# A change to a kernel

A Trainium2 kernel in raw Bass. Each change is traced through the code before it is run; then its result is given, and at the end why.

## The inputs

From the reference program:

~~~python
kernel_name = 'mk_gnn_resnorm_d2_gnn_r8_830ef0'
~~~

The reference program's inputs, by name, type and shape:

~~~text
x: float32 [6250, 64]
src: int32 [200000]
dst: int32 [200000]
edge_type_5: int32 [200000]
edge_weight: float32 [200000]
edge_weight_n2: float32 [200000]
L0_gnn_W0: float32 [5, 64, 64]
L0_gnn_Al0: float32 [5, 64, 64]
L0_gnn_Ar0: float32 [5, 64, 64]
L0_gnn_W1: float32 [5, 64, 64]
L0_gnn_Al1: float32 [5, 64, 64]
L0_gnn_Ar1: float32 [5, 64, 64]
L0_gnn_Wres: float32 [64, 64]
L0_gnn_bres: float32 [64]
L1_gnn_W: float32 [64, 64]
L1_gnn_b: float32 [64]
L1_gnn_deg_coeff: float32 [2]
L1_gnn_coeff_param: float32 [3]
L1_gnn_scale_param: float32 [1]
~~~

## The kernel

This version passes the check below. Parts that the changes do not touch are left out, as marked.

~~~python
from contextlib import ExitStack, contextmanager
import concourse.bass as bass
from concourse import mybir
F32 = mybir.dt.float32
I32 = mybir.dt.int32
ALU = mybir.AluOpType
ACT = mybir.ActivationFunctionType
AX = mybir.AxisListType
DVE, POOL, SP = mybir.EngineType.DVE, mybir.EngineType.Pool, mybir.EngineType.SP
P = 128
F = 64
T = 5
# ... lines 13 to 17 left out
NODES = 6250
NT = -(-NODES // P)
# ... lines 20 to 22 left out
ROWS = 112
JT = 14
ROWLEN = JT * P
ET = ROWS * JT
FULLROWS = EDGES // ROWLEN
TAIL = EDGES - FULLROWS * ROWLEN
PAD_SRC = NPAD - 1
PAD_DST = NODES - 1
WIN = 80
STRIP = P
TWIN = 8
GROUPS = ROWS // 2
# ... lines 35 to 40 stand in the diff
PAIRS = GROUPS // 2
BT = 8
NB = ET // BT
TAB = NPAD + P
CH = 7
NCH = NT // CH
A_IDX, A_W, A_BASE, A_REL, A_LO, A_KEY = range(6)
A_DST, A_SRC = A_REL, A_LO
NA = 6
TINY = 1e-30
def take(eng, sem, n=1):
    eng.wait_ge(sem, n).then_inc(sem, -n)
def build(nc, A, out):
    ctx = ExitStack()
    with ctx:
# ... lines 56 to 63 left out
        def scope():
# ... lines 65 to 67 left out
            sems = sorted(scopes.pop(), key=lambda s: s.num)
# ... lines 69 to 75 left out
                nc.release_semaphore(s)
        def sb(name, shape, dt=F32, c=ctx):
            return c.enter_context(nc.sbuf_tensor(name, shape, dt))
        def psum(name, shape, c=ctx):
            return c.enter_context(nc.psum_tensor(name, shape, F32))
        ident = sb("ident", [P, P])
# ... lines 82 to 88 stand in the diff
        w0 = sb("w0", [F, T * F + T * HEADS])
        w1 = sb("w1", [F, T * F + T + F])
        w2 = sb("w2", [F, F])
        bres = sb("bres", [P, F])
        b2 = sb("b2", [P, F])
        deg = sb("deg", [P, 2])
        coeff = sb("coeff", [P, 8])
        mom = sb("mom", [P, 4, NT])
        offs = sb("offs", [1, 2 * ROWS * 8], I32)
        firsts = sb("firsts", [1, 2 * ROWS], I32)
# ... lines 99 to 103 left out
        offs_d = nc.dram_tensor("offs_d", [ROWS, 16], I32)
        firsts_d = nc.dram_tensor("firsts_d", [ROWS, 2], I32)
# ... lines 106 to 108 left out
        with scope() as s1, nc.Block() as block:
            raw_s, raw_d, raw_t = (sb(n, [P, ROWLEN], I32, s1) for n in ("raw_s", "raw_d", "raw_t"))
            row = sb("row", [P, NA, ROWLEN], F32, s1)
# ... lines 112 to 114 left out
            off_f = sb("off_f", [P, 2, JT], F32, s1)
            off_i = sb("off_i", [P, 16], I32, s1)
            bad = sb("bad", [P, 8], F32, s1)
            turn = sb("turn", [P, 2, NA, P], F32, s1)
# ... lines 119 to 127 left out
            s_id, s_idm, s_off, s_offd, s_offl = (sem(n) for n in ("s_id", "s_idm", "s_off", "s_offd", "s_offl"))
# ... lines 129 to 136 left out
            def _(sp):
                sp.wait_ge(s_pad, 6)
                for dst, src in ((raw_s, A["src"]), (raw_d, A["dst"]), (raw_t, A["edge_type_5"]),
                                 (row[:, A_W, :], A["edge_weight"]), (row[:, A_BASE, :], A["edge_weight_n2"])):
                    sp.dma_start(dst[0:FULLROWS, :], src[0:FULLROWS * ROWLEN].rearrange("(p n) -> p n", n=ROWLEN)).then_inc(s_rows, 16)
                    sp.dma_start(dst[FULLROWS:ROWS, 0:TAIL], src[FULLROWS * ROWLEN:EDGES].rearrange("(p n) -> p n", p=1)).then_inc(s_rows, 16)
                full = (GROUPS - 1) * 2 * ROWLEN
                sp.dma_start(first[0:ROWS - 2, 1:2], A["dst"][0:full].rearrange("(g n) -> g n", n=2 * ROWLEN)[:, 0:1]
                             .rearrange("g (a o) -> g a o", a=1).to_broadcast([GROUPS - 1, 2, 1])).then_inc(s_first, 16)
                sp.dma_start(first[ROWS - 2:ROWS, 1:2], A["dst"][full:full + 1].partition_broadcast(2)).then_inc(s_first, 16)
# ... lines 147 to 149 left out
                sp.dma_start(offs_d.ap(), off_i[0:ROWS, :]).then_inc(s_offd, 16)
                sp.dma_start(firsts_d.ap(), first[0:ROWS, :]).then_inc(s_offd, 16)
                sp.wait_ge(s_offd, 32)
                sp.dma_start(offs[:, :], offs_d.ap().rearrange("(o r) k -> o (r k)", o=1)).then_inc(s_offl, 16)
                sp.dma_start(firsts[:, :], firsts_d.ap().rearrange("(o r) k -> o (r k)", o=1)).then_inc(s_offl, 16)
                sp.wait_ge(s_offl, 32)
                sp.wait_ge(s_x, 32)
            @block.gpsimd
            def _(pool):
# ... lines 159 to 170 stand in the diff
                                   pattern=[[-1, P]], channel_multiplier=1).then_inc(s_id, 1)
                pool.iota(iota_p[:, :], [[0, 1]], base=NPAD, channel_multiplier=1,
                          allow_small_or_imprecise_dtypes=True).then_inc(s_id, 1)
                pool.iota(iota_f[:, :], [[1, NT * TWIN]], base=0, channel_multiplier=0,
                          allow_small_or_imprecise_dtypes=True).then_inc(s_id, 1)
            @block.scalar
            def _(act):
# ... lines 178 to 189 left out
                for l in range(2):
                    act.wait_ge(s_wt, l + 1)
                    act.activation(wt[l][:, :, :], ps_w[l][0:F, 0:T * F].rearrange("k (t n) -> k t n", t=T), ACT.Copy).then_inc(s_wtc, 1)
# ... lines 193 to 198 left out
                act.activation(lg[0:ROWS, :], lg[0:ROWS, :], ACT.Exp, scale=-1.0).then_inc(a, 1)
                act.wait_ge(a, 4)
                act.activation(lg[0:ROWS, :], lg[0:ROWS, :], ACT.Ln, bias=1.0).then_inc(s_sp, 1)
                act.wait_ge(s_rowready, 1)
                for q in range(2):
                    act.sem_inc(s_turn_free[q], 1)
                with act.Fori(0, JT // 2) as i:
                    for q in range(2):
                        take(act, s_turn_free[q])
                        act.activation(turn[0:ROWS, q, :, :], row[0:ROWS, :, bass.ds(i * (2 * P) + q * P, P)], ACT.Copy).then_inc(s_turn_in[q], 1)
            @block.vector
            def _(dve):
# ... lines 211 to 217 left out
                dve.memset(raw_s[lo96:ROWS, :], PAD_SRC).then_inc(s_pad, 1)
                dve.memset(raw_d[lo96:ROWS, :], PAD_DST).then_inc(s_pad, 1)
                dve.memset(raw_t[lo96:ROWS, :], 0).then_inc(s_pad, 1)
                dve.memset(row[lo96:ROWS, A_W, :], 0.0).then_inc(s_pad, 1)
                dve.memset(row[lo96:ROWS, A_BASE, :], 0.0).then_inc(s_pad, 1)
# ... lines 223 to 226 left out
                dve.tensor_reduce(asum[1][:, :], al[1][:, :, :], AX.X, ALU.add).then_inc(s_asum, 1)
# ... lines 228 to 230 left out
                dve.scalar_tensor_tensor(csm[:, 4:5], cin[:, 3:4], -1.0, cin[:, 3:4], ALU.mult, ALU.max).then_inc(s_csm, 1)
# ... lines 232 to 242 left out
                R = slice(0, ROWS)
                base, rel, lo, key = (row[R, k, :] for k in (A_BASE, A_REL, A_LO, A_KEY))
                link(dve.tensor_scalar(z[R, :], base, deg[R, 0:1], deg[R, 1:2], ALU.mult, ALU.add))
                dve.scalar_tensor_tensor(lg[R, :], z[R, :], -1.0, z[R, :], ALU.mult, ALU.max).then_inc(s_z, 1)
# ... lines 247 to 249 left out
                link(dve.tensor_scalar(off_f[R, 1, :], off_f[R, 0, :], first_f[R, 1:2], None, ALU.add))
                link(dve.memset(off_i[:, :], 0))
                dve.tensor_copy(off_i[R, :].rearrange("p (b k) -> p b k", b=2)[:, :, 0:HT], off_f[R, 0, :].rearrange("p (b k) -> p b k", b=2)).then_inc(s_off, 1)
                dve.scalar_tensor_tensor(row[R, A_IDX, :], raw_s[R, :], float(T), raw_t[R, :], ALU.mult, ALU.add)
                dve.tensor_scalar(rel, raw_d[R, :], first_f[R, 0:1], None, ALU.subtract)
                dve.tensor_scalar(hi[R, :], raw_s[R, :], 7, None, ALU.arith_shift_right)
                link(dve.tensor_tensor(key.rearrange("p (j q) -> p j q", q=P), raw_d[R, :].rearrange("p (j q) -> p j q", q=P),
                                       off_f[R, 1, :].rearrange("p (j o) -> p j o", o=1).to_broadcast([ROWS, JT, P]), ALU.subtract))
                dve.tensor_reduce(bad[R, 0:1], rel, AX.X, ALU.max)
                dve.tensor_reduce(bad[R, 1:2], key, AX.X, ALU.max)
                dve.tensor_reduce(bad[R, 2:3], rel, AX.X, ALU.min)
                dve.tensor_reduce(bad[R, 3:4], key, AX.X, ALU.min)
                link(dve.tensor_reduce(bad[R, 4:5], off_f[R, 0, :], AX.X, ALU.min))
                dve.tensor_scalar(bad[R, 0:1], bad[R, 0:1], float(WIN - 1), None, ALU.is_gt)
                dve.tensor_scalar(bad[R, 1:2], bad[R, 1:2], float(TWIN - 1), None, ALU.is_gt)
                link(dve.tensor_scalar(bad[R, 2:5], bad[R, 2:5], 0.0, None, ALU.is_lt))
                dve.tensor_reduce(bad[R, 5:6], bad[R, 0:5], AX.X, ALU.add).then_inc(s_bad, 1)
                dve.scalar_tensor_tensor(lo, hi[R, :], float(-P), raw_s[R, :], ALU.mult, ALU.add)
                link(dve.scalar_tensor_tensor(key, hi[R, :], float(TWIN), key, ALU.mult, ALU.add))
                link(dve.tensor_tensor(base, raw_s[R, :], raw_d[R, :], ALU.not_equal))
                link(dve.tensor_tensor(base, base, row[R, A_W, :], ALU.mult))
                dve.wait_ge(s_sp, 1)
                link(dve.scalar_tensor_tensor(z[R, :], z[R, :], 0.0, lg[R, :], ALU.max, ALU.add))
                dve.tensor_tensor(base, base, z[R, :], ALU.mult).then_inc(s_rowready, 1)
# ... lines 274 to 277 left out
                dve.wait_ge(s_badsum, 1)
                link(dve.tensor_copy(flags[0:1, 0:1], ps_w[0][0:1, 0:1]))
                for q in range(2):
                    dve.sem_inc(s_turned_free[q], 1)
                with dve.Fori(0, JT // 2) as i:
                    for q in range(2):
# ... lines 284 to 290 stand in the diff
            def _(pe):
                pe.wait_ge(s_id, 4)
                pe.wait_ge(s_wts, 16 * 8)
                for l, w in enumerate((w0, w1)):
                    for t in range(T):
                        last = pe.transpose(ps_w[l][0:F, t * F:(t + 1) * F], w[:, t * F:(t + 1) * F], ident[0:F, 0:F])
# ... lines 297 to 306 left out
                pe.matmul(ps_w[0][0:1, 0:1], bad[0:ROWS, 5:6], ones[0:ROWS, :], start=True, stop=True).then_inc(s_badsum, 1)
                with pe.Fori(0, JT // 2) as i:
                    for q in range(2):
                        take(pe, s_turn_in[q])
                        take(pe, s_turned_free[q])
                        for k in range(NA):
                            at = k // 3 * 512 + k % 3 * ROWS
                            last = pe.transpose(ps_turn[q][:, at:at + ROWS], turn[0:ROWS, q, k, :], ident[0:ROWS, 0:ROWS])
                        last.then_inc(s_turned[q], 1)
        def table_phase(layer):
# ... lines 317 to 320 left out
            with scope() as s2, nc.Block() as block:
# ... lines 322 to 332 left out
                def _(dve):
                    with dve.Fori(0, NCH) as i:
                        dve.tensor_copy(stage[:, :].rearrange("p (c f) -> p c f", f=F), node_in[:, bass.ds(i * CH, CH), :]).then_inc(s_stage, 1)
                        take(dve, s_prod)
                        dve.sem_inc(s_h_free, 1)
                        att = prod[:, :, T * F:T * F + natt]
                        dve.scalar_tensor_tensor(lk[:, :, :], att, SLOPE, att, ALU.mult, ALU.max).then_inc(s_lk, 1)
# ... lines 340 to 353 left out
                def _(sp):
                    rows = tab_l[layer].ap().rearrange("(i p t) f -> p i (t f)", p=P, t=T)
                    with sp.Fori(0, NCH) as i:
                        take(sp, s_msg)
                        sp.sem_inc(s_next, 1)
                        sp.dma_start(rows[:, bass.ds(i * CH, CH), :], msg[:, bass.ds(i * CH, CH), :]).then_inc(s_out, 16)
# ... lines 360 to 372 left out
                def _(act):
                    act.sem_inc(s_h_free, 4)
                    act.sem_inc(s_next, 1)
                    with act.Fori(0, NCH) as i:
                        take(act, s_xt)
                        for k, n in ((0, 4), (1, CH - 4)):
                            last = act.activation(xt[:, k * 4 * P:(k * 4 + n) * P], ps_t[:, k, 0:n * P], ACT.Copy)
                        last.then_inc(s_xt_copied, 1)
                        take(act, s_next)
                        for c in range(CH):
                            take(act, s_h)
                            if layer:
                                act.activation(skip[:, bass.ds(i * CH + c, 1), :].rearrange("p c f -> p (c f)"), ps_h[c % 4][:, T * F + natt:ncol], ACT.Copy)
                            act.activation(prod[:, c, :], ps_h[c % 4][:, 0:T * F + natt], ACT.Copy).then_inc(s_prod if c == CH - 1 else s_h_free, 1)
                        take(act, s_lk)
                        act.activation(lk[:, :, :], lk[:, :, :], ACT.Sigmoid).then_inc(s_att, 1)
        def general_edges(n):
            with scope() as s5, nc.Block() as block:
# ... lines 391 to 398 left out
                def _(dve):
                    dve.memset(raw[0][96:ROWS, :], PAD_SRC).then_inc(s_pad, 1)
                    dve.memset(raw[1][96:ROWS, :], PAD_DST).then_inc(s_pad, 1)
                    dve.memset(zeros[:, :], 0.0).then_inc(s_z, 1)
                    dve.wait_ge(s_rows, 64)
                    dve.tensor_copy(rowf[0:ROWS, 0, :], raw[0][0:ROWS, :])
                    dve.tensor_copy(rowf[0:ROWS, 1, :], raw[1][0:ROWS, :]).then_inc(s_f, 1)
# ... lines 406 to 412 stand in the diff
                def _(act):
                    act.wait_ge(s_f, 1)
                    act.sem_inc(s_back, 1)
                    with act.Fori(0, JT) as i:
                        take(act, s_back)
                        act.activation(turn[0:ROWS, :, :], rowf[0:ROWS, :, bass.ds(i * P, P)], ACT.Copy).then_inc(s_in, 1)
                @block.tensor
                def _(pe):
                    with pe.Fori(0, JT) as i:
                        take(pe, s_in)
                        for k in range(2):
                            last = pe.transpose(ps[:, k * ROWS:(k + 1) * ROWS], turn[0:ROWS, k, :], ident[0:ROWS, 0:ROWS])
# ... lines 425 to 429 left out
                def _(sp):
                    sp.wait_ge(s_pad, 2)
                    for k, name in enumerate(("src", "dst")):
                        sp.dma_start(raw[k][0:FULLROWS, :], A[name][0:FULLROWS * ROWLEN].rearrange("(p n) -> p n", n=ROWLEN)).then_inc(s_rows, 16)
                        sp.dma_start(raw[k][FULLROWS:ROWS, 0:TAIL], A[name][FULLROWS * ROWLEN:EDGES].rearrange("(p n) -> p n", p=1)).then_inc(s_rows, 16)
# ... lines 435 to 438 left out
        def edge_phase(n, tabs, width, key, tables):
            ng = len(tabs)
            with scope() as s3, nc.Block() as block:
                idx = sb(f"idx{n}", [P, 2, ng, BT], I32, s3)
                keyf = sb(f"keyf{n}", [P, 2, BT], F32, s3)
                rows = sb(f"rows{n}", [P, 2, ng, BT, width], F32, s3)
# ... lines 445 to 452 left out
                ps_sum = psum(f"ps_sum{n}", [P, BT * F], s3)
                s_idx = [sem(f"s_idx{n}{q}") for q in range(2)]
                s_idx_free = [sem(f"s_idx_free{n}{q}") for q in range(2)]
                s_got = [sem(f"s_got{n}{q}", True) for q in range(2)]
                s_rows_free = [sem(f"s_rows_free{n}{q}") for q in range(2)]
                s_key, s_wm, s_sum = sem(f"s_key{n}"), sem(f"s_wm{n}"), sem(f"s_sum{n}")
# ... lines 459 to 464 left out
                def _(pool):
                    def gather(q, first=False):
# ... lines 467 to 469 left out
                        for g in range(ng):
                            for k in range(BT):
                                pool.indirect_dma_start(rows[:, q, g, k, :], None, tabs[g][0].ap(),
                                                        bass.IndirectOffsetOnAxis(ap=idx[:, q, g, k:k + 1], axis=0)).then_inc(s_got[q], 16)
                    def scatter(q, done=None):
                        take(pool, s_out)
                        for k in range(BT):
                            if done is not None:
                                pool.wait_ge(s_add[k], done).then_inc(s_out_free[1 - q], 1)
                            pool.indirect_dma_start(tables[k].ap(), bass.IndirectOffsetOnAxis(ap=sidx[:, q, k:k + 1], axis=0),
                                                    outm[:, q, k, :], None, compute_op=ALU.add).then_inc(s_add[k], 16)
# ... lines 481 to 495 left out
                def _(act):
                    for q in range(2):
                        act.sem_inc(s_idx_free[q], 1)
                    with act.Fori(0, NB // 2) as i:
                        for q in range(2):
# ... lines 501 to 503 left out
                            last.then_inc(s_idx[q], 1)
                            act.activation(keyf[:, q, :], edge[:, key, bass.ds(i * (2 * BT) + q * BT, BT)], ACT.Copy).then_inc(s_keyf, 1)
                @block.tensor
                def _(pe):
                    pe.sem_inc(s_key_free, 1)
                    with pe.Fori(0, NB // 2) as i:
                        for q in range(2):
# ... lines 511 to 515 left out
                            last.then_inc(s_key, 1)
# ... lines 517 to 521 left out
                def _(dve):
# ... lines 523 to 525 left out
                    for q in range(2):
                        dve.sem_inc(s_out_free[q], BT)
                    with dve.Fori(0, NB // 2) as i:
                        for q in range(2):
                            at = i * (2 * BT) + q * BT
# ... lines 531 to 533 left out
                            dve.sem_inc(s_key_free, 1)
# ... lines 535 to 542 left out
                            dve.wait_ge(s_got[q], i * (16 * BT * ng) + 16 * BT * ng).then_inc(s_idx_free[q], 1)
                            if n < 2:
                                wq = edge[:, A_W, bass.ds(at, BT)].rearrange("p (k o) -> p k o", o=1).to_broadcast([P, BT, F])
                                dve.tensor_tensor(wmsg[:, :, :], rows[:, q, 0, :, :], wq, ALU.mult).then_inc(s_wm, 1)
                            else:
                                link(dve.tensor_tensor(wmsg[:, :, :], rows[:, q, 0, :, 0:F], rows[:, q, 1, :, 0:F], ALU.mult))
                                link(dve.tensor_reduce(sc[:, 0, :], wmsg[:, :, :], AX.X, ALU.add))
                                link(dve.tensor_tensor(sc[:, 1, :], rows[:, q, 0, :, F], rows[:, q, 1, :, F], ALU.mult))
                                link(dve.tensor_scalar(sc[:, 1, :], sc[:, 1, :], EPS_SIM, None, ALU.max))
                                link(dve.reciprocal(sc[:, 2, :], sc[:, 1, :]))
                                link(dve.tensor_tensor(sc[:, 0, :], sc[:, 0, :], sc[:, 2, :], ALU.mult))
                                link(dve.tensor_scalar(sc[:, 3, :], sc[:, 0, :], 0.0, coeff[:, 0:1], ALU.max, ALU.mult))
                                link(dve.tensor_scalar(sc[:, 4, :], sc[:, 0, :], 0.0, coeff[:, 1:2], ALU.min, ALU.mult))
                                link(dve.tensor_tensor(sc[:, 3, :], sc[:, 3, :], sc[:, 4, :], ALU.add))
                                link(dve.tensor_tensor(sc[:, 5, :], sc[:, 3, :], edge[:, A_BASE, bass.ds(at, BT)], ALU.mult))
                                cq = sc[:, 5, :].rearrange("p (k o) -> p k o", o=1).to_broadcast([P, BT, F])
                                dve.tensor_tensor(wmsg[:, :, :], rows[:, q, 1, :, 0:F], cq, ALU.mult).then_inc(s_wm, 1)
                            take(dve, s_sum)
                            dve.sem_inc(s_rows_free[q], 1)
                            dve.tensor_copy(outm[:, q, :, :], ps_sum[:, :].rearrange("p (k f) -> p k f", k=BT)).then_inc(s_out, 1)
        def general_sums(n):
            with scope() as s6, nc.Block() as block:
# ... lines 565 to 573 left out
                def _(dve):
                    for k in range(BT):
                        dve.wait_ge(s_load[k % 2], 16 * (k // 2 + 1))
                        if k:
                            dve.wait_ge(s_used, k)
                            dve.tensor_tensor(acc[:, :, :], acc[:, :, :], buf[k % 2][:, :, :], ALU.add).then_inc(s_used, 1)
                        else:
                            dve.tensor_copy(acc[:, :, :], buf[0][:, :, :]).then_inc(s_used, 1)
                for other in (block.scalar, block.tensor, block.gpsimd):
                    other(lambda eng: eng.sem_inc(v, 1))
        def general_path(n):
            general_edges(n)
            tabs = [(tab_l[n], A_IDX)] if n < 2 else [(tab_g, A_SRC), (tab_g, A_DST)]
            edge_phase(n, tabs, F if n < 2 else F + 1, A_DST if n < 2 else A_SRC, sums[n])
            general_sums(n)
        def fast_path(l):
# ... lines 590 to 596 stand in the diff
                    turned = [sb(f"turned{l}{k}", [P, 4 * P], F32, s8) for k in range(2)]
                    idx = sb(f"fidx{l}", [P, RB, JT], I32, s8)
                    rows = sb(f"frows{l}", [P, RB, JT, F], F32, s8)
                    hot = sb(f"hot{l}", [P, 2, JT, WIN], F32, s8)
                    hot_lo = sb(f"hot_lo{l}", [P, 2, HT, P], F32, s8)
                    hot_key = sb(f"hot_key{l}", [P, KB, NT * TWIN], F32, s8)
                    zcol = sb(f"zcol{l}", [P, 1], F32, s8)
                    ps_sum = [psum(f"fps_sum{l}{k}", [P, 512], s8) for k in range(2)]
                    ps_b = [psum(f"fps_b{l}{k}", [P, 512], s8) for k in range(KB)]
                    ps_t = [psum(f"fps_t{l}{k}", [P, 512], s8) for k in range(2)]
                    def fs(name):
                        return sem(f"f{l}_{name}")
                    s_idx, s_idx_free, s_rows_free = ([fs(f"{n}{q}") for q in range(RB)] for n in ("idx", "idx_free", "rows_free"))
                    s_got = [sem(f"f{l}_got{q}", True) for q in range(RB)]
                    s_wm, s_agg, s_key, s_b = (fs(n) for n in ("wm", "agg", "key", "b"))
                    s_full, s_zeroed, s_stored = ([fs(f"{n}{k}") for k in range(2)] for n in ("full", "zeroed", "stored"))
# ... lines 613 to 619 stand in the diff
                    def _(pool):
                        for q in range(RB):
                            pool.sem_inc(s_rows_free[q], 1)
                        with pool.Fori(0, LOOPS) as i:
                            for u in range(SLOTS):
                                q = u % RB
                                take(pool, s_idx[q])
                                take(pool, s_rows_free[q])
                                for k in range(JT):
                                    pool.indirect_dma_start(rows[:, q, k, :], None, tab_l[l].ap(),
                                                            bass.IndirectOffsetOnAxis(ap=idx[:, q, k:k + 1], axis=0)).then_inc(s_got[q], 16)
                    @block.scalar
                    def _(act):
                        def zero(part, n):
                            return act.activation(part, zcol[:, 0:1].rearrange("p (a b) -> p a b", a=1).to_broadcast([P, n, STRIP]), ACT.Copy)
                        def pieces(k, u):
                            for piece in PER[u]:
                                a, b = piece[0], piece[-1] + 1
                                j = side(k, piece)
                                take(act, s_t)
# ... lines 640 to 647 stand in the diff
                        zero(strip[0][:, :, :], NT).then_inc(s_zeroed[0], 1)
# ... lines 649 to 657 stand in the diff
                            take(act, s_stored[j], 16)
                    @block.sync
                    def _(sp):
                        def store(slot, k):
                            for n, piece in enumerate(PIECES):
                                take(sp, s_piece)
                                if n == len(PIECES) - 1:
                                    sp.sem_inc(s_zeroed[k], 1)
                                a, b = piece[0], piece[-1] + 1
                                j = side(k, piece)
                                sp.dma_start(adj.ap()[l, bass.ds(slot, 1), :, a * P:b * P].rearrange("o w n -> (o w) n"), turned[j][:, 0:(b - a) * P]).then_inc(s_stored[j], 16)
# ... lines 669 to 673 left out
                    def _(pe):
# ... lines 675 to 681 left out
                        def sum_row(u):
                            take(pe, s_wm)
                            for k in range(JT):
                                last = pe.matmul(ps_sum[u % 2][0:F, 0:WIN], rows[:, u % RB, k, :], hot[:, u % 2, k, :], start=(k == 0), stop=(k == JT - 1))
                            last.then_inc(s_agg, 1)
                        pe.sem_inc(s_t_free, 2)
                        with pe.Fori(0, LOOPS) as i:
                            for u in range(SLOTS):
                                todo = list(PER[u % 4])
                                for k in range(HT):
                                    take(pe, s_key)
# ... lines 693 to 699 stand in the diff
                            for piece in PER[u]:
                                turn(1, piece)
                    @block.vector
                    def _(dve):
# ... lines 704 to 738 stand in the diff
                                for k in range(HT):
                                    n = u * HT + k
                                    take(dve, s_b)
# ... lines 742 to 748 stand in the diff
                                        add_sums(u - 1)
                                if u % 4 == 3:
                                    take(dve, v)
                                    dve.sem_inc(s_full[st], 1)
                                    dve.sem_inc(v, 1)
                                dve.wait_ge(s_got[u % RB], i * (SLOTS // RB * JT * 16) + (u // RB + 1) * JT * 16).then_inc(s_idx_free[u % RB], 1)
                                dve.tensor_tensor(rows[:, u % RB, :, :], rows[:, u % RB, :, :], per_edge(A_W, row * JT, JT, F), ALU.mult).then_inc(s_wm, 1)
                            add_sums(SLOTS - 1)
                        take(dve, v_agg)
                        take(dve, v)
                turn_back(f"l{l}", sums_t, F, ident[0:F, 0:F])
        def turn_back(name, cols, k, eye):
            with scope() as s9, nc.Block() as block:
# ... lines 762 to 765 left out
                def _(pool):
                    pool.sem_inc(s_sp, 1)
# ... lines 768 to 771 left out
                def _(act):
                    with act.Fori(0, NCH) as i:
                        take(act, s_out)
                        act.activation(acc[:, bass.ds(i * CH, CH), :], ps[:, 0:CH * F].rearrange("p (c f) -> p c f", f=F), ACT.Copy).then_inc(s_free, 1)
                @block.vector
                def _(dve):
                    dve.sem_inc(s_free, 1)
                    with dve.Fori(0, NCH) as i:
                        take(dve, s_free)
                        dve.tensor_copy(stage[0:k, :], cols[0:k, bass.ds(i * (CH * P), CH * P)]).then_inc(s_in, 1)
# ... lines 782 to 799 left out
        def layer_norm(dve, link, s_var, s_std, out_ap, src, tmp):
# ... lines 801 to 805 left out
            dve.tensor_scalar(mom[:, 1, :], mom[:, 1, :], 1.0 / F, EPS_LN, ALU.mult, ALU.add).then_inc(s_var, 1)
# ... lines 807 to 811 left out
        with scope() as s10, nc.Block() as block:
# ... lines 813 to 819 left out
            def _(dve):
                dve.tensor_scalar(nbuf[0][:, :, :], acc[:, :, :], 0.0, None, ALU.min).then_inc(s_low, 1)
                dve.tensor_scalar(nbuf[1][:, :, :], acc[:, :, :], 0.0, -1.0, ALU.max, ALU.add).then_inc(v, 1)
                dve.wait_ge(v, 1)
                dve.wait_ge(s_exp, 1)
                dve.tensor_tensor(acc[:, :, :], nbuf[0][:, :, :], nbuf[1][:, :, :], ALU.add).then_inc(v, 1)
# ... lines 826 to 828 left out
        with ExitStack() as s4:
          unit_t = sb("unit_t", [P, NGPAD], F32, s4)
          with scope() as s11, nc.Block() as block:
# ... lines 832 to 890 left out
            def _(dve):
# ... lines 892 to 898 left out
                with dve.Fori(0, NCH) as i:
                    dve.tensor_copy(stage[:, :].rearrange("p (c f) -> p c f", f=F), x_sb[:, bass.ds(i * CH, CH), :]).then_inc(s_stage, 1)
# ... lines 901 to 905 left out
                dve.tensor_reduce(mom[:, 0, :], tmp[:, :, :], AX.X, ALU.add).then_inc(s_sq, 1)
# ... lines 907 to 917 left out
                dve.sem_inc(s_utc, 1)
                with dve.Fori(0, NCH) as i:
                    take(dve, s_utc)
                    dve.tensor_copy(stage2[:, :, :, :], tmp[:, bass.ds(i * CH, CH), :].rearrange("p c (o f) -> p c o f", o=1).to_broadcast([P, CH, 2, F])).then_inc(s_u, 1)
                take(dve, s_utc)
          def dense_path():
            with ExitStack() as s12:
# ... lines 925 to 934 left out
                with scope() as s13, nc.Block() as block:
# ... lines 936 to 943 left out
                    def _(sp):
                        with sp.Fori(0, GROUPS) as g:
                            at = nc.values_load(firsts[0:1, bass.ds(4 * g + 1, 1)], engines=[SP], min_val=0, max_val=NODES - 1, skip_runtime_bounds_check_because="dst is below the number of nodes")
                            sp.dma_start(wh_g[:, bass.ds(g, 1), :], wh_rows.ap()[bass.ds(at, STRIP), :].rearrange("p (o f) -> p o f", o=1)).then_inc(s_whg, 16)
                        for k in range(NBUF):
                            sp.sem_inc(s_adj_free[k], 1)
                        half = GROUPS // 2
                        with sp.Fori(0, NSB) as b:
                            for p in range(PAIRS):
                                g = 2 * p
                                take(sp, s_adj_free[p % NBUF])
                                sp.dma_start(adj_b[:, p % NBUF, :, :], adj.ap()[g // half, g % half + 1:g % half + 3, :, bass.ds(b * SB, SB)].rearrange("g w n -> w g n")).then_inc(s_adj[p % NBUF], 16)
                    @block.gpsimd
                    def _(pool):
                        with pool.Fori(0, PAIRS) as p:
                            for h in range(2):
                                at = nc.values_load(firsts[0:1, bass.ds(8 * p + (4 * h + 1), 1)], engines=[POOL], min_val=0, max_val=NODES - 1, skip_runtime_bounds_check_because="dst is below the number of nodes")
                                pool.tensor_copy(unit_g[h * F:(h + 1) * F, bass.ds(p, 1), :].rearrange("p o w -> p (o w)"), unit_t[h * F:(h + 1) * F, bass.ds(at, STRIP)]).then_inc(s_ug, 1)
                        pool.wait_ge(s_ug, GROUPS)
                        with pool.Fori(1, NSB) as b:
                            take(pool, s_us_free)
                            for h in range(2):
                                pool.tensor_copy(unit_s[h * F:(h + 1) * F, h, :], unit_t[h * F:(h + 1) * F, bass.ds(b * SB, SB)]).then_inc(s_us, 1)
                    @block.tensor
                    def _(pe):
# ... lines 969 to 995 left out
                        pe.sem_inc(s_o_free, 1)
# ... lines 997 to 1002 left out
                    def _(act):
                        def keep(b):
                            take(act, s_o)
                            act.sem_inc(s_adj_free[(PAIRS - 1) % NBUF], 1)
                            act.activation(out_t[:, bass.ds(b * SB, SB)], ps_o[:, 0:SB], ACT.Copy).then_inc(s_o_free, 1)
                        def positive(b, first=False):
# ... lines 1009 to 1013 left out
                            act.sem_inc(s_us_free, 1)
                        for h in range(2):
                            act.wait_ge(s_us0, 1)
                            act.activation(unit_s[h * F:(h + 1) * F, h, :], unit_t[h * F:(h + 1) * F, 0:SB], ACT.Copy).then_inc(s_us, 1)
# ... lines 1018 to 1023 left out
                    def _(dve):
                        def blend(p):
                            take(dve, s_pos)
                            dve.scalar_tensor_tensor(con[:, p % CB, :, :], ps_c[p % 2][:, :, 0:SB], coeff[:, 5:6], pos[:, p % 2, :, :], ALU.mult, ALU.add).then_inc(s_blend, 1)
                        def weigh(p, b):
                            dve.wait_ge(s_blend, b * PAIRS + (p + 1))
                            dve.wait_ge(s_adj[p % NBUF], b * (16 * PAIRS // NBUF) + (p // NBUF + 1) * 16)
                            dve.tensor_tensor(con[:, p % CB, :, :], con[:, p % CB, :, :], adj_b[:, p % NBUF, :, :], ALU.mult).then_inc(s_con, 1)
# ... lines 1032 to 1041 left out
          with nc.Else():
            general_path(2)
            with scope() as _, nc.Block() as block:
                s_sg, s_o = sem("s_sg"), sem("s_other")
                @block.vector
                def _(dve):
                    dve.tensor_scalar(acc[:, :, :], acc[:, :, :], coeff[:, 6:7], None, ALU.mult).then_inc(s_sg, 1)
                    dve.wait_ge(s_sg, 1)
                for other in (block.scalar, block.tensor, block.gpsimd, block.sync):
                    other(lambda eng: eng.sem_inc(s_o, 1))
# ... lines 1052 to 1092 left out
~~~

## The check

Each version is built for the chip and then run in the instruction-level simulator with its race detector on. The run must end, and the outputs must be finite and agree with the reference within bounds. A version can fail by a data race, a semaphore race, a deadlock, NaN or inf, wrong values, a read of memory that it has not written, or a refusal by the build. The simulator fills memory that was never written with NaN and refuses most reads of bytes that still belong to an earlier tile. The race detector takes semaphore waits and drains, with what follows from them, as order. Queue order serves between TensorE's matmuls and transposes, except in the row-tile case below; on another engine it does not order a compute instruction's write after an earlier compute instruction's read, whatever the distance. It also counts as data races, when nothing orders them, two engines on one PSUM bank and 32-partition quadrant, reads included; two matmuls from different row tiles of one tiling mode into one bank and quadrant; and two Pool instructions in which different Q7 cores both read or both write the same 16 partitions, the cores being counted from each operand's start partition. A wait on an engine's compute instruction covers its earlier compute instructions. Most reads of SBUF or PSUM bytes last written under another tensor's name are refused, padding included.

## Change 1, to the kernel above

~~~diff
--- before.py
+++ after.py
@@ -35,6 +35,7 @@
 NGPAD = NPAD + P
 LOOPS = 14
 SLOTS = ROWS // LOOPS
+RB = 4
 HT = JT // 2
 SB = 448
 NSB = NPAD // SB
@@ -82,7 +83,7 @@
         lower = sb("lower", [P, P])
         iota_p = sb("iota_p", [P, 1])
         iota_f = sb("iota_f", [P, NT * TWIN])
-        edge = sb("edge", [P, NA, ET])
+        edge = sb("edge", [P, NA, ET + RB * JT])
         x_sb = sb("x_sb", [P, NT, F])
         skip = sb("skip", [P, NT, F])
         acc = sb("acc", [P, NT, F])
@@ -159,12 +160,13 @@
                 pool.memset(ident[:, :], 0.0).then_inc(s_idm, 1)
                 pool.memset(lower[:, :], 1.0).then_inc(s_idm, 1)
                 pool.memset(ones[:, :], 1.0).then_inc(s_idm, 1)
+                pool.memset(edge[:, :, ET:ET + RB * JT], 0.0).then_inc(s_idm, 1)
                 pool.memset(eye2[:, :], 0.0).then_inc(s_idm, 1)
-                pool.wait_ge(s_idm, 4)
+                pool.wait_ge(s_idm, 5)
                 for h in range(2):
                     pool.affine_select(out=eye2[:, :], in_=eye2[:, :], compare_op=ALU.not_equal, fill=1.0, base=-h * F,
                                        pattern=[[-1, F]], channel_multiplier=1).then_inc(s_idm, 1)
-                    pool.wait_ge(s_idm, 5 + h)
+                    pool.wait_ge(s_idm, 6 + h)
                 pool.affine_select(out=ident[:, :], in_=ident[:, :], compare_op=ALU.not_equal, fill=1.0, base=0,
                                    pattern=[[-1, P]], channel_multiplier=1).then_inc(s_id, 1)
                 pool.affine_select(out=lower[:, :], in_=lower[:, :], compare_op=ALU.is_gt, fill=0.0, base=0,
@@ -284,7 +286,7 @@
                         take(dve, s_turned[q])
                         dve.sem_inc(s_turn_free[q], 1)
                         for h in range(2):
-                            last = dve.tensor_copy(edge.ap().rearrange("p a (r j) -> p a r j", j=JT)[:, 3 * h:3 * h + 3, :, bass.ds(2 * i + q, 1)].rearrange("p a r j -> p a (r j)"),
+                            last = dve.tensor_copy(edge.ap().rearrange("p a (r j) -> p a r j", j=JT)[:, 3 * h:3 * h + 3, 0:ROWS, bass.ds(2 * i + q, 1)].rearrange("p a r j -> p a (r j)"),
                                                    ps_turn[q][:, h * 512:h * 512 + 3 * ROWS].rearrange("p (a r) -> p a r", a=3))
                         last.then_inc(s_turned_free[q], 1)
             @block.tensor
@@ -406,7 +408,7 @@
                     with dve.Fori(0, JT) as i:
                         take(dve, s_out)
                         for k, arr in enumerate((A_SRC, A_DST)):
-                            last = dve.tensor_copy(edge.ap().rearrange("p a (r j) -> p a r j", j=JT)[:, arr, :, bass.ds(i, 1)].rearrange("p r j -> p (r j)"),
+                            last = dve.tensor_copy(edge.ap().rearrange("p a (r j) -> p a r j", j=JT)[:, arr, 0:ROWS, bass.ds(i, 1)].rearrange("p r j -> p (r j)"),
                                                    ps[:, k * ROWS:(k + 1) * ROWS])
                         last.then_inc(s_back, 1)
                 @block.scalar
@@ -590,7 +592,6 @@
             with ExitStack() as s7:
                 sums_t = sb(f"sums_t{l}", [F, NPAD + WIN], F32, s7)
                 with scope() as s8, nc.Block() as block:
-                    RB = 4
                     KB = 4
                     AHEAD = KB - 1
                     strip = [sb(f"strip{l}{k}", [P, NT, STRIP], F32, s8) for k in range(2)]
@@ -613,7 +614,7 @@
                     s_t, s_t_free, s_piece = (fs(n) for n in ("t", "t_free", "piece"))
                     v, v_agg, s_zc = fs("v"), fs("v_agg"), fs("zc")
                     PIECES = [list(range(k, min(k + 4, NT))) for k in range(0, NT, 4)]
-                    PER = [PIECES[0:4], PIECES[4:7], PIECES[7:10], PIECES[10:13]]
+                    PER = [PIECES[0:4], PIECES[4:8], PIECES[8:12], PIECES[12:13]]
                     def side(k, piece):
                         return (piece[0] // 4 + (1 - k) * len(PIECES)) % 2
                     @block.gpsimd
@@ -640,8 +641,10 @@
                                 take(act, s_stored[j], 16)
                                 act.activation(turned[j][:, 0:(b - a) * P], ps_t[j][:, 0:(b - a) * P], ACT.Copy).then_inc(s_t_free, 1)
                                 zero(strip[k][:, a:b, :], b - a).then_inc(s_piece, 1)
-                        for q in range(RB):
-                            act.sem_inc(s_idx_free[q], 1)
+                        def indices(u, row):
+                            act.activation(idx[:, u % RB, :], edge[:, A_IDX, bass.ds(row * JT, JT)], ACT.Copy).then_inc(s_idx[u % RB], 1)
+                        for u in range(RB):
+                            indices(u, u)
                         for j in range(2):
                             act.sem_inc(s_stored[j], 16)
                         act.wait_ge(s_zc, 1)
@@ -649,9 +652,9 @@
                         zero(strip[1][:, :, :], NT).then_inc(s_full[1], 1)
                         with act.Fori(0, LOOPS) as i:
                             for u in range(SLOTS):
+                                pieces(1 - u // 4, u % 4)
                                 take(act, s_idx_free[u % RB])
-                                act.activation(idx[:, u % RB, :], edge[:, A_IDX, bass.ds(i * (SLOTS * JT) + u * JT, JT)], ACT.Copy).then_inc(s_idx[u % RB], 1)
-                                pieces(1 - u // 4, u % 4)
+                                indices(u, i * SLOTS + (u + RB))
                         for u in range(4):
                             pieces(1, u)
                         for j in range(2):
@@ -693,7 +696,7 @@
                                     pe.matmul(ps_b[(u * HT + k) % KB][:, 0:NT * TWIN], hot_lo[:, u % 2, k, :], hot_key[:, (u * HT + k) % KB, :], start=True, stop=True).then_inc(s_b, 1)
                                     if k == 0 and u > 0:
                                         sum_row(u - 1)
-                                    if k % 2 == 1 or (k == 6 and todo):
+                                    if todo and (k % 2 == 1 or k == HT - 1):
                                         turn(1 - u // 4, todo.pop(0))
                             sum_row(SLOTS - 1)
                         for u in range(4):
@@ -704,35 +707,32 @@
                         dve.memset(zcol[:, :], 0.0).then_inc(s_zc, 1)
                         dve.memset(sums_t[:, :], 0.0).then_inc(v_agg, 1)
                         dve.sem_inc(v, 1)
+                        windows = {}
+                        def per_edge(array, at, n, width):
+                            return edge[:, array, bass.ds(at, n)].rearrange("p (k o) -> p k o", o=1).to_broadcast([P, n, width])
+                        def one_hot(out_ap, array, at, n, width):
+                            return dve.tensor_tensor(out_ap, iota_f[:, 0:width].rearrange("p (o c) -> p o c", o=1).to_broadcast([P, n, width]),
+                                                     per_edge(array, at, n, width), ALU.is_equal)
+                        def key(i, n):
+                            at = i * (SLOTS * HT) + (n + l * (ET // 2))
+                            dve.tensor_scalar(hot_key[:, n % KB, :], iota_f[:, :], edge[:, A_KEY, bass.ds(at, 1)], edge[:, A_BASE, bass.ds(at, 1)],
+                                              ALU.is_equal, ALU.mult).then_inc(s_key, 1)
+                        def add_sums(u):
+                            take(dve, s_agg)
+                            dve.sem_inc(s_rows_free[u % RB], 1)
+                            take(dve, v_agg)
+                            part = sums_t[:, bass.ds(windows[u], WIN)]
+                            dve.tensor_tensor(part, part, ps_sum[u % 2][0:F, 0:WIN], ALU.add).then_inc(v_agg, 1)
+                        one_hot(hot_lo[:, 0, :, :], A_LO, l * (ET // 2), HT, P)
+                        for n in range(AHEAD):
+                            key(0, n)
                         with dve.Fori(0, LOOPS) as i:
-                            windows = {}
-                            def per_edge(array, at, n, width):
-                                return edge[:, array, bass.ds(at, n)].rearrange("p (k o) -> p k o", o=1).to_broadcast([P, n, width])
-                            def one_hot(out_ap, array, at, n, width):
-                                return dve.tensor_tensor(out_ap, iota_f[:, 0:width].rearrange("p (o c) -> p o c", o=1).to_broadcast([P, n, width]),
-                                                         per_edge(array, at, n, width), ALU.is_equal)
-                            def tile_at(n):
-                                return i * (SLOTS * HT) + (n + l * (ET // 2))
-                            def key(n):
-                                if n < SLOTS * HT:
-                                    dve.tensor_scalar(hot_key[:, n % KB, :], iota_f[:, :], edge[:, A_KEY, bass.ds(tile_at(n), 1)], edge[:, A_BASE, bass.ds(tile_at(n), 1)],
-                                                      ALU.is_equal, ALU.mult).then_inc(s_key, 1)
-                            def add_sums(u):
-                                take(dve, s_agg)
-                                dve.sem_inc(s_rows_free[u % RB], 1)
-                                take(dve, v_agg)
-                                part = sums_t[:, bass.ds(windows[u], WIN)]
-                                dve.tensor_tensor(part, part, ps_sum[u % 2][0:F, 0:WIN], ALU.add).then_inc(v_agg, 1)
-                            one_hot(hot_lo[:, 0, :, :], A_LO, tile_at(0), HT, P)
-                            for n in range(AHEAD):
-                                key(n)
                             for u in range(SLOTS):
                                 row = i * SLOTS + u
                                 _, (windows[u],) = nc.values_load_multi_w_load_instructions(firsts[0:1, bass.ds(2 * row, 1)], engines=[DVE], min_val=0, max_val=NODES - 1, skip_runtime_bounds_check_because="the windows were checked")
                                 e = i * (SLOTS * 8) + (u * 8 + l * ROWS * 8)
                                 _, offv = nc.values_load_multi_w_load_instructions(offs[0:1, bass.ds(e, HT)], engines=[DVE], min_val=0, max_val=STRIP - TWIN, skip_runtime_bounds_check_because="the windows were checked")
-                                if u < SLOTS - 1:
-                                    one_hot(hot_lo[:, (u + 1) % 2, :, :], A_LO, tile_at((u + 1) * HT), HT, P)
+                                one_hot(hot_lo[:, (u + 1) % 2, :, :], A_LO, i * (SLOTS * HT) + ((u + 1) * HT + l * (ET // 2)), HT, P)
                                 st = u // 4
                                 if u % 4 == 0:
                                     take(dve, s_zeroed[st])
@@ -742,7 +742,7 @@
                                     take(dve, v)
                                     part = strip[st][:, :, bass.ds(offv[k], TWIN)]
                                     dve.tensor_tensor(part, part, ps_b[n % KB][:, 0:NT * TWIN].rearrange("p (h w) -> p h w", w=TWIN), ALU.add).then_inc(v, 1)
-                                    key(n + AHEAD)
+                                    key(i, n + AHEAD)
                                     if k == 2:
                                         one_hot(hot[:, u % 2, :, :], A_REL, row * JT, JT, WIN)
                                     if k == 3 and u > 0:
~~~

### Trace

1. The diff, hunk by hunk.
- `RB = 4` moves to module level.
- `edge` grows from ET = 112·14 = 1568 to 1568+56 = 1624 columns in each of 6 arrays.
- Pool gets a memset of `edge[:, :, ET:ET + RB * JT]` on `s_idm`, and the waits become 5 and `6 + h`.
- Two tensor_copy destinations get `0:ROWS`.
- The local RB goes; `PER` becomes 4, 4, 4, 1 pieces.
- ACT: `s_idx_free` is no longer seeded; `indices` fills four `idx` slots first, then runs after `pieces` for row u+4.
- PE: the `turn` condition is changed.
- DVE: helpers move out of the loop; the first `one_hot` and three `key` calls run once, and the loop prefetches over the trip edge.

2. Pool counts. Before `wait_ge(s_idm, 5)` the increments are ident, lower, ones, edge, eye2: five. h = 0 raises to 6 and waits 6; h = 1 raises to 7 and waits 7. Each affine_select on `eye2` still follows its predecessor's completion. Any wait on `s_idm` by another engine would be in left-out lines; the printed PE waits on `s_id` 4, whose increments are issued after those waits. The memset is fp32 into SBUF from partition 0, legal for Pool. DVE writes columns below 1568 in this block and Pool writes 1568 to 1623, so they are disjoint.

3. Destination shapes. 1624/14 = 116 rows, so `(r j)` divides. With `0:ROWS`, r has 112 entries and each copy writes 3·112 elements, equal to the `3 * ROWS` source. In `general_edges` 112 equals `ROWS` again. Without the slice they would have been 116; that is closed.

4. New reads past ET. The last `indices` call has i = 13, u = 7: row 104+11 = 115, columns 1610 to 1623, the last of the tensor. Last `one_hot` for l = 1: 13·56 + 56 + 784 = 1568, seven columns. Last `key`: n = 58, at = 728+58+784 = 1570. All lie inside memset bytes, under the name `edge`, written in an earlier block. For l = 0 the reads at 784 to 790 are real data. Nothing is unwritten.

5. Do the prefetched keys overwrite a live slot? `hot_key` has 4 slots. At n = 53 the write goes to 56 % 4 = 0, last read by matmul 52; DVE has just taken `s_b` for matmul 53, which covers 52. n = 54 and 55 write slots 1 and 2, read by 53 and 54. The next trip's n = 0 reads slot 0, n = 1 slot 1, n = 2 slot 2, and n = 0's key writes slot 3, whose reader was matmul 55, covered by `s_b` of the new matmul 0. 56 is a multiple of 4, so the rotation lines up.

6. `hot_lo`. At u = 7 the write goes to (8 % 2) = 0, read by row 6's matmuls 42 to 48, whose `s_b` DVE took. The next trip's row 0 reads side 0; PE takes the `s_key` of n = 56, queued on DVE after that `one_hot`, and a wait covers earlier ones. At u = 0 side 1 is rewritten after all of row 7's `s_b`. Data: i·56 + 56 equals (i+1)·56, which is the next trip's first tile. Values agree; likewise key(i, 56) equals key(i+1, 0).

7. `idx` handshake. Slots 0..3 are filled with rows 0..3 and `s_idx` is 1 each; Pool takes them. DVE at the end of row u waits for the gather count `s_got`, then raises `s_idx_free[u%4]`; ACT takes it and writes row u+4. For u = 3, slot 3 gets row 7; for u = 7, i = 0, slot 3 gets row 11, which Pool uses in trip 1 at u = 3. The wait on `s_got` orders the DMA's read of `idx` before the overwrite. `s_idx` cannot reach 2 in use, since the refill follows the gather.

8. Does moving the take behind `pieces` close a cycle? ACT at u needs PE's turns of u, which need `s_t_free` (2 credits, refilled by ACT in the same `pieces`). PE's matmul 5 and 6 of u may stall on turns at k = 5; ACT is then in `pieces(u)` provided it passed `s_idx_free` of u-1. DVE raised that at the end of row u-1, before the `s_wm` that PE's `sum_row(u-1)` takes at k = 0 of u. The gather of row u depends on an index written four rows earlier, and on `s_rows_free` from `add_sums(u-4)` at row u-3. No circular wait appears, and the final take, row 111, has its DVE increment.

9. Pieces. NT = 49 gives 13 pieces; 4+4+4+1 = 13. PE pops at k = 1, 3, 5, 6: four for u%4 = 0, 1, 2, and one at k = 1 for 3; `todo and` guards the empty list. ACT walks the same `PER[u]` in the same order, and SP walks `PIECES`, so `side` parity is kept. The last piece of strip 1 comes in u = 3, before `take(dve, s_zeroed[st])` at u = 4; strip 0 finishes in u = 7, before the next u = 0. The bodies of `turn` and the SP loop are partly left out, but depend only on that order.

10. Surpluses. `s_key` ends at 3, each `s_idx` at 1; the old code ended with `s_idx_free` at 1 and `s_t_free` at 2. The clear in `scope` is left out, but it had to handle leftovers. The extra `hot_key` values are finite (padding 0) and unused; the extra `idx` rows are never gathered.

11. Space in the fast path, bytes per partition. Persistent: ident and lower 1024, iotas 1572, edge 38976, x/skip/acc 37632, w0 1440, w1 1556, w2/bres/b2 768, deg and coeff 40, mom 784, offs 7168, firsts 896: about 91856. Fast path: sums_t 25408, strips 50176, turned 4096, idx 224, rows 14336, hot 8960, hot_lo 7168, hot_key 6272, zcol 4: 116644. The sum is about 208500 against about 212992 (the Trainium skill's SBUF page: 224 KiB less 16). About 4.4 KiB remain for lines 99 to 103, which are left out; names such as `eye2` are small. The dense path adds 1344 bytes too, but NBUF and CB are not shown.

12. Builder forms. `bass.ds` now sometimes gets plain integers, in `indices(u, u)` and `key(0, n)`; nothing printed suggests refusal. `windows` is filled in each u before `add_sums` reads it.

13. Weighing. No fault is certain. The riskiest access is the prefetched `hot_lo[:, 0]` write at u = 7, closed by the seven `take(dve, s_b)` of row 6 and by PE's `take(pe, s_key)`. What remains is space in unseen scopes. The forecast is a pass.

Verdict before the run: it passes the check (chance of passing: 82 in 100).

### Result

The version passed the check.

## Why change 1 passed

A near version failed with a data race:

~~~text
RaceCondition: Single-core race (core 0)
WRITE(hot_key0) without proper synchronization with prior op WRITE(hot_key0) which is DVE instruction #145, but this WRITE is only synchronized with DVE instructions through #142.
Prior Instruction I-1815 : DVE Memset out=[dt.float32@hot_key0_set:[[1568, 128], [1, 1568]]] mode=Const constant=0 
[cut]
~~~

From that version to this one (the hunks that bear on the fault; 11 others are left out):

~~~diff
--- before.py
+++ after.py
@@ -704,28 +707,25 @@
                         dve.memset(zcol[:, :], 0.0).then_inc(s_zc, 1)
                         dve.memset(sums_t[:, :], 0.0).then_inc(v_agg, 1)
-                        dve.memset(hot_key[:, :, :], 0.0)
                         dve.sem_inc(v, 1)
+                        windows = {}
+                        def per_edge(array, at, n, width):
+                            return edge[:, array, bass.ds(at, n)].rearrange("p (k o) -> p k o", o=1).to_broadcast([P, n, width])
+                        def one_hot(out_ap, array, at, n, width):
+                            return dve.tensor_tensor(out_ap, iota_f[:, 0:width].rearrange("p (o c) -> p o c", o=1).to_broadcast([P, n, width]),
+                                                     per_edge(array, at, n, width), ALU.is_equal)
+                        def key(i, n):
+                            at = i * (SLOTS * HT) + (n + l * (ET // 2))
+                            dve.tensor_scalar(hot_key[:, n % KB, :], iota_f[:, :], edge[:, A_KEY, bass.ds(at, 1)], edge[:, A_BASE, bass.ds(at, 1)],
+                                              ALU.is_equal, ALU.mult).then_inc(s_key, 1)
+                        def add_sums(u):
+                            take(dve, s_agg)
+                            dve.sem_inc(s_rows_free[u % RB], 1)
+                            take(dve, v_agg)
+                            part = sums_t[:, bass.ds(windows[u], WIN)]
+                            dve.tensor_tensor(part, part, ps_sum[u % 2][0:F, 0:WIN], ALU.add).then_inc(v_agg, 1)
+                        one_hot(hot_lo[:, 0, :, :], A_LO, l * (ET // 2), HT, P)
+                        for n in range(AHEAD):
+                            key(0, n)
                         with dve.Fori(0, LOOPS) as i:
-                            windows = {}
-                            def per_edge(array, at, n, width):
-                                return edge[:, array, bass.ds(at, n)].rearrange("p (k o) -> p k o", o=1).to_broadcast([P, n, width])
-                            def one_hot(out_ap, array, at, n, width):
-                                return dve.tensor_tensor(out_ap, iota_f[:, 0:width].rearrange("p (o c) -> p o c", o=1).to_broadcast([P, n, width]),
-                                                         per_edge(array, at, n, width), ALU.is_equal)
-                            def tile_at(n):
-                                return i * (SLOTS * HT) + (n + l * (ET // 2))
-                            def key(n):
-                                if n < SLOTS * HT:
-                                    dve.tensor_scalar(hot_key[:, n % KB, 0:16], iota_f[:, 0:16], edge[:, A_KEY, bass.ds(tile_at(n), 1)], edge[:, A_BASE, bass.ds(tile_at(n), 1)],
-                                                      ALU.is_equal, ALU.mult).then_inc(s_key, 1)
-                            def add_sums(u):
-                                take(dve, s_agg)
-                                dve.sem_inc(s_rows_free[u % RB], 1)
-                                take(dve, v_agg)
-                                part = sums_t[:, bass.ds(windows[u], WIN)]
-                                dve.tensor_tensor(part, part, ps_sum[u % 2][0:F, 0:WIN], ALU.add).then_inc(v_agg, 1)
-                            one_hot(hot_lo[:, 0, :, :], A_LO, tile_at(0), HT, P)
-                            for n in range(AHEAD):
-                                key(n)
                             for u in range(SLOTS):
                                 row = i * SLOTS + u
@@ -744,5 +743,5 @@
                                     part = strip[st][:, :, bass.ds(offv[k], TWIN)]
                                     dve.tensor_tensor(part, part, ps_b[n % KB][:, 0:NT * TWIN].rearrange("p (h w) -> p h w", w=TWIN), ALU.add).then_inc(v, 1)
-                                    key(n + AHEAD)
+                                    key(i, n + AHEAD)
                                     if k == 2:
                                         one_hot(hot[:, u % 2, :, :], A_REL, row * JT, JT, WIN)
~~~

The tightest place is the carry of `key` and `hot_lo` over the loop edge. At n = 53, `key(i, n + AHEAD)` writes slot 56 % 4 = 0. Just before, `take(dve, s_b)` has waited for matmul 53, which covers matmul 52, the slot's last reader. Matmul 52 itself took `s_key`, so the same wait also orders the new write after the old one. Since 56 is a multiple of 4, the next trip finds its slots in place; for `hot_lo`, 8 rows keep the two sides aligned.

The near version had `dve.memset(hot_key[:, :, :], 0.0)` without an increment, and `key` then wrote columns 0:16 with no wait on it. The message gives the rule: the later write was synchronized only through DVE #142, the memset being #145. Queue order on DVE did not count for write after write. The later write is likely the first `key(n)`; the cut message does not name it. Here the memset is gone and `hot_key[:, n % KB, :]` with `iota_f[:, :]` writes all 392 columns, so slots need no filling and their first write has no predecessor in the printed block.

On a chip. No chip run of this version is shown, and a pass in the simulator leaves that open.

The trace in hindsight. The forecast was right. Steps 5 and 6 decided it: slots 0, 1, 2 at n = 53, 54, 55 and the `hot_lo` sides recount correctly. Step 5 looks only at readers; the same `s_b` wait closes write after write as well.

Step 8 is false in "PE's matmul 5 and 6 of u may stall on turns at k = 5": matmul 5 is issued before that `turn`, so only matmul 6 follows it. Its conclusion stands. In step 10 "(padding 0)" holds only for l = 1: for l = 0 the extra keys come from the real columns 784 to 786, as step 4 says; they are unused either way.

The space sum in step 11 recounts (91856 + 116644 = 208500), with HEADS not printed. That step rested on left-out lines, as did the turn credits in step 8 and the scope clearing in step 10. The pass settles these doubts for the check.

To carry over. When a rotating buffer's prefetch is carried over a loop edge, follow each slot's last write and last read to a wait before the next write. An initial memset on the same DVE queue also needs a wait or an explicit drain before a later write to its bytes.
